# A change to a kernel

A Trainium2 kernel in raw Bass. Each change is traced through the code before it is run; then its result is given, and at the end why.

## The inputs

From the reference program:

~~~python
kernel_name = 'mk_conv_attn_hybrid_d2_conv_nchw256_r2_53d833'
~~~

The reference program's inputs, by name, type and shape:

~~~text
x: float32 [4, 128, 32, 32]
L0_conv_theta_w: float32 [64, 128]
L0_conv_phi_w: float32 [64, 128]
L0_conv_proj_w: float32 [128, 128]
L1_attn_Wk: float32 [128, 128]
L1_attn_bk: float32 [128]
L1_attn_Wq: float32 [128, 128]
L1_attn_bq: float32 [128]
L1_attn_Wv: float32 [128, 128]
L1_attn_bv: float32 [128]
L1_ffn_Wg: float32 [128, 8]
L1_ffn_bg: float32 [8]
L1_ffn_W1: float32 [8, 128, 512]
L1_ffn_b1: float32 [8, 512]
L1_ffn_W2: float32 [8, 512, 128]
L1_ffn_b2: float32 [8, 128]
~~~

## The kernel

This version passes the check below. Parts that the changes do not touch are left out, as marked.

~~~python
import math
from contextlib import ExitStack
import concourse.bass as bass
from concourse import mybir
F32 = mybir.dt.float32
# ... lines 6 to 11 stand in the diff
AX = mybir.AxisListType
P = 128
B = 4
S = 1024
T = S // P
TT = B * T
PAIRS = T // 2
# ... lines 19 to 22 left out
WS = 64.0
HALF = 512
VW = P + 1
CST = 128.0
RK = 0.5 ** (1.0 / 3.0)
TOP = 2.0 ** 15
E = 8
HID = 512
HC = HID // P
TR = 2 * P
CAP = TT * P + TR
CT = CAP // TR
MT = TT
FIRST = 8
SECOND = 8
THIRD = (2 * TT - E) // 2 - FIRST - SECOND
WHOLE = FIRST + SECOND + THIRD
HALVES = 2 * TT + E - 1 - 2 * WHOLE
REST = HALVES + HALVES % 2
# ... lines 42 to 48 stand in the diff
    ds = bass.ds
    with ExitStack() as ctx:
        def sb(name, shape, dt):
            return ctx.enter_context(nc.sbuf_tensor(name, shape, dt))
        def ps(name, shape, dt=F32):
            return ctx.enter_context(nc.psum_tensor(name, shape, dt))
        def sem(name):
            return ctx.enter_context(nc.semaphore(name))
        X = sb("X", [P, B, S], F32)
        X16 = sb("X16", [P, 2, S], F16)
# ... lines 59 to 65 stand in the diff
        VL = sb("VL", [P, 4, T, P], F16)
        EH = sb("EH", [P, 2, T, S], F16)
        EL = sb("EL", [P, 2, T, S], F16)
        E32 = sb("E32", [P, 2, S], F32)
        mx = sb("mx", [P, T], F32)
        mx16 = sb("mx16", [P, 2, PAIRS], F16)
        ident16 = sb("ident16", [P, P], F16)
        ident32 = sb("ident32", [P, P], F32)
        ones16 = sb("ones16", [P, P], F16)
        B2 = sb("B2", [P, P], F16)
        B232 = sb("B232", [P, P], F32)
        pick = sb("pick", [P, E, P], F16)
        W32 = sb("W32", [P, 5, P], F32)
        W16 = sb("W16", [P, 2, 3, 2, P], F16)
# ... lines 80 to 86 stand in the diff
        lnc = sb("lnc", [P, 2], F32)
        lnv = sb("lnv", [P, 2], F32)
# ... lines 89 to 97 left out
        WG16 = sb("WG16", [P, 2, E], F16)
# ... lines 99 to 101 left out
        topf = sb("topf", [P, 2, T], F32)
# ... lines 103 to 108 left out
        picked = sb("picked", [P, E, T], F16)
        tri = sb("tri", [P, P], F16)
# ... lines 111 to 116 left out
        posi = sb("posi", [P, 2, B * T], U32)
        gap = sb("gap", [P, B, T], F32)
# ... lines 119 to 127 stand in the diff
        half_ends = sb("half_ends", [P, MT], F32)
        iotaj = sb("iotaj", [P, max(REST, THIRD)], F32)
# ... lines 130 to 145 left out
        tabf = sb("tabf", [P, 2, WHOLE + REST], F32)
        tabi = sb("tabi", [P, 2, WHOLE + REST], I32)
        padrow = sb("padrow", [P, E], I32)
        ones16f = sb("ones16f", [P, 2 * E], F32)
        W1H = sb("W1H", [P, E * HID], F16)
        W1L = sb("W1L", [P, E * HID], F16)
        QK0 = QK[:].rearrange("p a b c -> p (a b c)")
        W2HL = QK0[:, 0:8 * S].rearrange("p (g k d) -> p g k d", g=E * HC, k=2)
# ... lines 154 to 161 stand in the diff
               for t in (EL0, QK0[:, 8 * S:]) for b in range(t.shape[1] // (2 * TR))]
        yid = sb("yid", [P, Y_BUFS, 2], U32)
        VL0 = VL[:].rearrange("p a t c -> p (a t c)")
# ... lines 165 to 172 stand in the diff
        PR = ps("PR", [P, 2, HALF])
        GR = PV[:, 1, 0:3 * P]
# ... lines 175 to 180 left out
        const_ready = sem("const_ready")
        zero_ready = sem("zero_ready")
        preset = sem("preset")
        vecs = sem("vecs")
# ... lines 185 to 188 left out
        w1_in = sem("w1_in")
        w1_row_in = sem("w1_row_in")
        w1_zeroed = sem("w1_zeroed")
# ... lines 192 to 223 left out
        iotas = sem("iotas")
        tri_zero = sem("tri_zero")
        wexp_in = sem("wexp_in")
        wexp_scaled = sem("wexp_scaled")
# ... lines 228 to 234 left out
        scattered = [sem(f"scattered{c}") for c in range(B)]
# ... lines 236 to 242 left out
        pad_done = sem("pad_done")
        pad_static = sem("pad_static")
# ... lines 245 to 250 stand in the diff
        hl_ready = sem("hl_ready")
        y_full = sem("y_full")
# ... lines 253 to 308 left out
        def rows_half(h):
            return MX[:, h * HALF:(h + 1) * HALF].bitcast(F16)
# ... lines 311 to 331 left out
        def loads_of(j):
            return sum(16 if k < WHOLE else 16 * len(halves(k)) for k in range(j % IN_BUFS, j + 1, IN_BUFS))
        block = ctx.enter_context(nc.Block())
        @block.sync
        def _(sp):
# ... lines 337 to 341 left out
            for j, (w, bias) in enumerate(((Wq, bq), (Wk, bk), (Wv, bv))):
                sp.dma_start(W32[:, 2 + j, :], w).then_inc(b_in, 16)
                sp.dma_start(W0b[:, j, :], w[0, :].partition_broadcast(P)).then_inc(b_in, 16)
            sp.dma_start(Wg32[:], Wg).then_inc(g_in, 16)
            sp.dma_start(Wg0b[:], Wg[0, :].partition_broadcast(P)).then_inc(g_in, 16)
# ... lines 347 to 352 left out
                sp.dma_start(B232[r:r + E, :], b2).then_inc(b2_in, 16)
            def row(m, h):
# ... lines 355 to 369 stand in the diff
                    sp.dma_start(Xw.rearrange("p (e c d) -> p e c d", e=E, c=HC),
                                 W2.rearrange("e (c h) d -> h e c d", c=HC)).then_inc(wexp_in, 16)
                row(m, 0)
# ... lines 373 to 379 stand in the diff
                if m == 1:
# ... lines 381 to 399 stand in the diff
                    k = listed_at(j, q)
                    r = sp.value_load(tabi[0:1, 0, k:k + 1], min_val=0, max_val=2 * E * CT + E - 1)
                    sp.dma_start(tin[:, b, q], zbuf[ds(r * P, P), :]).then_inc(tin_full[b], 16)
            H = T // 2
            def load_outputs(k, first, n):
                y_rows = ybuf[2 * P * first:2 * P * (first + n), :].rearrange("(t p s) c -> p t s c", p=P, s=2)
# ... lines 406 to 411 left out
            def written(tiles_):
                for b in range(Y_BUFS):
# ... lines 414 to 420 stand in the diff
            for j in range(FIRST):
                load_tile(j)
            sp.wait_ge(table_ready, 4)
            sp.wait_ge(scattered[2], 16 * 2 * T)
# ... lines 425 to 432 stand in the diff
                load_tile(j)
# ... lines 434 to 446 left out
        def _(pool):
            nc.gpsimd.memset(ident32[:], 0.0).then_inc(zero_ready, 1)
            pool.wait_ge(zero_ready, 1)
            nc.gpsimd.affine_select(out=ident32[:], in_=ident32[:], compare_op=ALU.not_equal, fill=1.0, base=0,
                                    pattern=[[-1, P]], channel_multiplier=1).then_inc(zero_ready, 1)
# ... lines 452 to 461 stand in the diff
            iot(iotaj[:], [[1, max(REST, THIRD)]], base=0, **kw).then_inc(iotas, 1)
            iot(ecap[:], [[CAP, E]], base=0, **kw).then_inc(iotas, 1)
            iot(ecapt[:], [[CT, E]], base=0, **kw).then_inc(iotas, 1)
            iot(ecaph[:], [[2 * CT, E]], base=0, **kw).then_inc(iotas, 1)
            iot(start[:], [[CAP, E]], base=0, **kw).then_inc(iotas, 1)
            nc.gpsimd.memset(restart[:], 1.0).then_inc(iotas, 1)
# ... lines 468 to 474 stand in the diff
            nc.gpsimd.memset(QK[0:CE, :, 1, :], 0.0).then_inc(preset, 1)
# ... lines 476 to 478 left out
            nc.gpsimd.memset(ZZ[:, :, 0:1], CST).then_inc(preset, 1)
            nc.gpsimd.memset(ZZ[:, :, P:P + 1], 0.0).then_inc(preset, 1)
# ... lines 481 to 487 left out
            def scatter(first, n):
                for k in range(first, first + n):
# ... lines 490 to 496 stand in the diff
            for s in STEPS:
# ... lines 498 to 501 left out
                def normalise(a_, i):
                    n = i + (PAIRS * a_ + 1)
                    t = ds(i * 2 + T * (a_ % B), 2)
                    k = ds(i * 2, 2)
# ... lines 506 to 512 left out
                    nc.gpsimd.tensor_tensor(ZZ[:, t, 1:P], ZC[:, :, 1:P], wide(rstd[:, a_ % 2, k], 1), ALU.mult)
                    nc.gpsimd.tensor_tensor(Z[:, :, 1:P], ZC[:, :, 1:P], wide(rstd[:, a_ % 2, k], 1), ALU.mult).then_inc(zh_ready, 1)
                def split_last(i):
                    pool.wait_ge(z_ready, i + 1)
                    t = T * (a % B) + 2 * i
                    nc.gpsimd.tensor_tensor(ZZ[:, t:t + 2, P + 1:2 * P], (Z, ZC)[i % 2][:, :, 1:P], ZZ[:, t:t + 2, 1:P],
                                            ALU.subtract).then_inc(z_split, 1)
                def split(a_, i):
                    pool.wait_ge(zh_ready, i + (PAIRS * a_ + 1))
                    t = ds(i * 2 + T * (a_ % B), 2)
                    nc.gpsimd.tensor_tensor(ZZ[:, t, P + 1:2 * P], Z[:, :, 1:P], ZZ[:, t, 1:P], ALU.subtract) \
                        .then_inc(z_split, 1)
                def e_low(w, i):
                    pool.wait_ge(sc_free, second_half(i + PAIRS * w, 1) + 2)
                    c = slice(HALF, S)
                    nc.gpsimd.tensor_tensor(EL[:, w % 2, ds(i * 2, 2), c], E32h[1], EH[:, w % 2, ds(i * 2, 2), c],
                                            ALU.subtract).then_inc(e32_free[1], 1)
                def e_low_first(i):
                    pool.wait_ge(sc_free, (2 if isinstance(i, int) and i == 0 else first_half(i, 1)) + 2)
                    c = slice(0, HALF)
                    nc.gpsimd.tensor_tensor(EL[:, 0, ds(i * 2, 2), c], E32h[0], EH[:, 0, ds(i * 2, 2), c],
# ... lines 534 to 541 left out
                    if late is not None:
                        e_low(*late)
# ... lines 544 to 552 stand in the diff
                                                ALU.subtract).then_inc(w1_augmented, 1)
                    pair(0, before)
                    if s == 2:
                        pool.wait_ge(w1_in, 32)
# ... lines 557 to 587 left out
            def put(j):
                b = j % Y_BUFS
                pool.wait_ge(y_ready, j + 1)
                for q in halves(j):
                    nc.gpsimd.indirect_dma_start(
                        out=ybuf, out_offset=bass.IndirectOffsetOnAxis(ap=yid[:, b, q:q + 1], axis=0),
                        in_=y32[b][:, q, :], in_offset=None).then_inc(y_out[b], 16)
# ... lines 595 to 597 left out
        def _(pe):
# ... lines 599 to 604 left out
            for s in STEPS:
# ... lines 606 to 616 left out
                def transposes(i):
# ... lines 618 to 621 left out
                    for h in range(2):
                        for q in range(2):
                            t = i * 2 + (T * (v % B) + q)
                            at = h * 256 + q * P
                            last = mm(o_[:, at:at + P], ZZ[:, ds(t, 1), h * P:(h + 1) * P], ident16[:], True, True)
# ... lines 627 to 629 left out
                def values(i, v=v):
# ... lines 631 to 635 left out
                    for q in range(2):
                        c = i * 256 + q * P
                        o_ = o[:, q * P:(q + 1) * P]
                        mm(o_, xh[:, ds(c, P)], W16[:, lay, 2, 0, :], True, False)
                        mm(o_, xh[:, ds(c, P)], W16[:, lay, 2, 1, :], False, False)
                        last = mm(o_, xl[:, ds(c, P)], W16[:, lay, 2, 0, :], False, True)
                    last.then_inc(pr_full[bank], 1)
                def projected(name, i, v=v):
# ... lines 644 to 647 left out
                    mm(o_, W16[:, lay, j, 0, :], xh[:, ds(i * 256, 256)], True, False)
                    mm(o_, W16[:, lay, j, 0, :], xl[:, ds(i * 256, 256)], False, False)
# ... lines 650 to 900 left out
            FT = [PR[:, h, :].bitcast(F16) for h in range(2)]
            def rows_T(j):
                pe.wait_ge(tin_full[j % IN_BUFS], loads_of(j))
                if j >= 2:
                    pe.wait_ge(zt_ready, j - 1)
# ... lines 906 to 918 left out
            def hidden(j):
# ... lines 920 to 922 left out
                pe.wait_ge(zt_ready, j + 1)
                if j >= 2:
                    pe.wait_ge(hl_ready, j - 1)
                for q in (None,) if j < WHOLE else halves(j):
                    e = expert(j, q)
                    r = slice(0, TR) if q is None else slice(q * P, (q + 1) * P)
                    for c in range(HC):
                        o_ = WIDE[b][:, c * TR:(c + 1) * TR][:, r]
                        w = ds(e * HID + c * P, P)
                        mm(o_, W1H[:, w], zT[:, b, 0, r], True, False)
                        mm(o_, W1H[:, w], zT[:, b, 1, r], False, False)
                        last = mm(o_, W1L[:, w], zT[:, b, 0, r], False, True)
                last.then_inc(h_full, 1)
            def output(j):
# ... lines 937 to 940 left out
                for q in halves(j):
                    if q == 0 or j >= WHOLE:
                        e = expert(j, q)
                        both = [W2HL[:, ds(e * HC + c, 1), :, :] for c in range(HC)]
                        mine = pick[:, ds(e, 1), :]
                    o_ = MX[:, b * HALF + q * TR:b * HALF + (q + 1) * TR]
                    for c in range(HC):
                        k = slice(c * TR + q * P, c * TR + (q + 1) * P)
# ... lines 949 to 972 left out
            for j in range(2, NT):
                if j == FIRST:
                    pe.wait_ge(table_ready, 4)
                if j == FIRST + SECOND:
# ... lines 977 to 1003 left out
        def _(act):
            def cp(o, i_, scale=1.0):
                return nc.scalar.activation(o, i_, ACT.Copy, scale=scale)
            nc.scalar.preload_act_table_set("natural_log_exp_and_others")
            act.wait_ge(wt_full, 1)
            for j in range(2):
                for h in range(2):
                    cp(W16[:, 0, j, 0, CE * h:CE * h + CE], SC[:, 0, CE * j:CE * j + CE], WS)
            cp(W16[:, 0, 2, 0, :], SC[:, 0, P:2 * P], WS).then_inc(w_hi, 1)
            def later_weights():
                act.wait_ge(aug_full, 1)
                cp(WT32[:].rearrange("p a b -> p (a b)"), GR[:, 0:2 * P]).then_inc(aug_copied, 1)
                cp(W16[:, 1, 2, 0, :], W32[:, 4, :], WS)
                cp(WG16[:, 0, :], Wg32[:], WS).then_inc(w_hi, 1)
                act.wait_ge(b2_in, 32)
                act.wait_ge(b2_zeroed, 1)
                for r in (0, 32):
                    cp(B2[r:r + E, :], B232[r:r + E, :], WS).then_inc(b2_high, 1)
            def gram_high():
                act.wait_ge(gram_full, 1)
                cp(W16[:, 1, 0, 0, :], GR[:, 2 * P:3 * P], WS).then_inc(w_hi, 1)
            FT = [PR[:, h, 0:TR].bitcast(F16) for h in range(2)]
# ... lines 1026 to 1032 stand in the diff
                def high_x():
                    if v > 0:
# ... lines 1035 to 1037 left out
                    cp(X16h[:], X[:, v, :]).then_inc(x_hi, 1)
                def residual_stream(v, n):
                    act.wait_ge(mx_full, n)
                    cp(TOK[:, T * v:T * v + T, :], MX[:]).then_inc(mx_free, 1)
# ... lines 1042 to 1048 stand in the diff
                    o = X16 if v >= UNITS else QK[:, slot(v), 2:4, :]
                    cp(o[:, :, ds(i * 256, 256)], rows_product().rearrange("p (h c) -> p h c", h=2)) \
                        .then_inc(pr_free[bank], 1)
                def values(i, v=v):
                    bank, product_ = product(v, "values")
                    act.wait_ge(pr_full[bank], used(v, "values", i) + 1)
                    cp(VH[:, v % 4, ds(i * 2, 2), 0:P], product_, 1 / WS).then_inc(pr_high[bank], 1)
                def projected(name, i, v=v):
                    bank, product_ = product(v, name)
                    act.wait_ge(pr_full[bank], used(v, name, i) + 1)
                    c = ds(i * 256, 256)
                    if name == "queries":
                        cp(QH[:, slot(v), c], product_, 1 / WS).then_inc(pr_high[bank], 1)
                    else:
                        cp(KH[0:CE, slot(v), c], product_[0:CE, :], 1 / WS)
                        cp(KL[CE:P, slot(v), c], product_[CE:P, :], 1 / WS).then_inc(pr_high[bank], 1)
                def exponentials(x, i, p, h):
# ... lines 1066 to 1075 left out
                    nc.scalar.activation(EH[:, x % 2, ds(i * 2 + p, 1), c], SC[:, p, :], ACT.Exp, scale=sc) \
                        .then_inc(sc_free, 1)
                def rstds(a_, i):
                    k = i + (PAIRS * a_ + 1)
                    act.wait_ge(mv_ready, 2 * i + (T * a_ + 2))
                    nc.scalar.activation(lnv[:], mv[:, a_ % 2, ds(i * 2, 2), 1], ACT.Ln, bias=lnc[:, 0:1]) \
# ... lines 1082 to 1122 left out
                def normalise(a_, i):
# ... lines 1124 to 1126 left out
                    for q in range(2):
                        k = 2 * i + q
                        t = T * (a_ % B) + k
                        for o_ in ((Z, ZC)[n % 2][:, q, 1:P], ZZ[:, t, 1:P]):
# ... lines 1131 to 1133 left out
                def turned():
                    for h in range(2):
                        act.wait_ge(mx_full, n_mx + h + 1)
                        c = slice(h * HALF, (h + 1) * HALF)
                        cp(X16[:, :, c], rows_half(h).rearrange("p (k c) -> p k c", k=2)).then_inc(mx_free, 1)
                def second_weights(i):
                    act.wait_ge(wexp_in, 16)
                    g = slice(i * T, (i + 1) * T)
                    cp(W2HL[:, g, 0, :], Xg[:, g, :], WS).then_inc(wexp_scaled, 1)
# ... lines 1143 to 1185 left out
                def residual_half(w, h):
                    act.wait_ge(tok_full, 2 * (w - 1) + h + 1)
                    t = T * w + h * PAIRS
                    cp(TOK[:, t:t + PAIRS, :], PV[:, 1, :]).then_inc(tok_free, 1)
# ... lines 1190 to 1234 left out
            def gelu(j):
# ... lines 1236 to 1239 left out
                nc.scalar.activation(h_, h_, ACT.Gelu, scale=1 / WS).then_inc(h_ready, 1)
# ... lines 1241 to 1243 left out
                cp(high, h_).then_inc(hh_ready, 1)
# ... lines 1245 to 1251 left out
            def second_results(k):
                act.wait_ge(y_in[k], 16)
                for t in range(PAIRS * k, PAIRS * (k + 1)):
                    y = yin[t // T][:, t % T, 1, :]
                    last = cp(y, y, WT[:, 1, t:t + 1])
                last.then_inc(y_scaled, 1)
            def result(k):
                act.wait_ge(o_full, k + 1)
                c = slice(k % 2 * HALF, (k % 2 + 1) * HALF)
                cp(X[:, k // 2, c], WIDE[k // 2 % 2][:, c]).then_inc(o_ready, 1)
# ... lines 1262 to 1266 left out
            for k in range(2 * (B - 1) - 2, 2 * B):
                result(k)
# ... lines 1269 to 1282 stand in the diff
            nc.vector.memset(bases[:, 2 * E:], float(2 * E * CT))
            nc.vector.memset(rec[:], 0.0).then_inc(mx_free, 1)
# ... lines 1285 to 1288 left out
            nc.vector.memset(nt[:], 0.0).then_inc(pr_free[0], 1)
            nc.vector.memset(r0[:], 0.0).then_inc(pr_free[1], 1)
            nc.vector.memset(mv[:], 0.0).then_inc(pr_free[2], 1)
            nc.vector.memset(nt2[:], 0.0).then_inc(pv_free, 2)
            nc.vector.memset(rstd[:], 0.0).then_inc(z_split, 1)
            dve.wait_ge(w_hi, 1)
            for j in range(2):
                for h in range(2):
                    w = W16[:, 0, j, :, CE * h:CE * h + CE]
                    nc.vector.scalar_tensor_tensor(out=w[:, 1, :], in0=SC[:, 0, CE * j:CE * j + CE], scalar=WS,
                                                   in1=w[:, 0, :], op0=ALU.mult, op1=ALU.subtract)
            nc.vector.scalar_tensor_tensor(out=W16[:, 0, 2, 1, :], in0=SC[:, 0, P:2 * P], scalar=WS,
                                           in1=W16[:, 0, 2, 0, :], op0=ALU.mult, op1=ALU.subtract).then_inc(w_ready, 1)
            def augment():
                dve.wait_ge(vecs, 2)
                dve.wait_ge(b_in, 16 * 9)
                nc.vector.scalar_tensor_tensor(out=W32[:, 2:5, :], in0=W0b[:], scalar=nvec[:, 0:1],
                                               in1=W32[:, 2:5, :], op0=ALU.mult, op1=ALU.add)
                dve.wait_ge(g_in, 48)
                nc.vector.scalar_tensor_tensor(out=Wg32[:], in0=Wg0b[:], scalar=nvec[:, 0:1], in1=Wg32[:],
                                               op0=ALU.mult, op1=ALU.add).then_inc(vecs, 1)
                dve.wait_ge(vecs, 3)
                nc.vector.tensor_scalar(Wg32[:], Wg32[:], svec[:, 0:1], None, ALU.mult)
                nc.vector.tensor_scalar(W32[:, 2:5, :], W32[:, 2:5, :], svec[:, 0:1], None, ALU.mult) \
                    .then_inc(augmented, 1)
            def later_weights():
                dve.wait_ge(w_hi, 3)
                for o, i_ in ((W16[:, 1, 0, :, :], GR[:, 2 * P:3 * P]), (W16[:, 1, 2, :, :], W32[:, 4, :])):
                    nc.vector.scalar_tensor_tensor(out=o[:, 1, :], in0=i_, scalar=WS, in1=o[:, 0, :], op0=ALU.mult,
                                                   op1=ALU.subtract).then_inc(w_ready, 1)
                nc.vector.scalar_tensor_tensor(out=WG16[:, 1, :], in0=Wg32[:], scalar=WS, in1=WG16[:, 0, :],
                                               op0=ALU.mult, op1=ALU.subtract).then_inc(w_ready, 1)
                dve.wait_ge(b2_high, 2)
                r = slice(32, 32 + E)
# ... lines 1323 to 1329 stand in the diff
                links += 1
                instruction.then_inc(chain, 1)
                dve.wait_ge(chain, links)
            def tops(c):
# ... lines 1334 to 1338 left out
                    nc.vector.max_index(topi[:, t, :], top[:, t, :], lg[:, t, :])
                nc.vector.tensor_tensor(gap[:, c, :], top[:, :, 1], top[:, :, 0], ALU.subtract).then_inc(gap_ready, 1)
# ... lines 1341 to 1347 stand in the diff
                link(last)
                nc.vector.tensor_tensor(picked[:], hot[:, 0], hot[:, 1], ALU.add).then_inc(picked_ready, 1)
            def weigh(part, t):
                dve.wait_ge(egap_ready, part)
                link(nc.vector.tensor_scalar(den[:, t], egap[:, t], 1.0, WS, ALU.add, ALU.mult))
                link(nc.vector.reciprocal(WT[:, 0, t], den[:, t]))
                link(nc.vector.tensor_tensor(WT[:, 1, t], egap[:, t], WT[:, 0, t], ALU.mult))
            def place(c):
# ... lines 1356 to 1359 left out
                link(nc.vector.tensor_tensor_scan(flat(befo), sums_[:, E * T - 1:2 * E * T - 1], flat(restart), 0.0,
                                                  ALU.add, ALU.mult))
                link(nc.vector.tensor_tensor(rank_base[:], befo[:], start[:].unsqueeze(2).to_broadcast([P, E, T]),
                                             ALU.add))
                nc.vector.tensor_tensor(flat(rows), sums_[:, 0:E * T], flat(rank_base), ALU.add)
                last = nc.vector.tensor_tensor(start[:], rank_base[:, :, T - 1],
                                               sums_[:, E * T:].rearrange("p (e t) -> p e t", e=E)[:, :, T - 1], ALU.add)
# ... lines 1367 to 1386 left out
            def segment_ends(segs):
                link(nc.vector.tensor_tensor_scan(ends[:, 0:segs], ones16f[:, 0:segs], tiles[:, 0:segs], 0.0, ALU.mult,
                                                  ALU.add))
# ... lines 1390 to 1398 left out
            def summed_past(at, n, segs):
                link(nc.vector.reduce_sum(tabf[:, 1, at:at + n], by_tile(past_at, n, segs), AX.X))
            def summed_jumps(at, n, segs):
                link(nc.vector.reduce_sum(tabf[:, 0, at:at + n], by_tile(jump_at, n, segs), AX.X))
            def listed(at, n, segs):
                j0 = slice(at, at + n)
                nc.vector.scalar_tensor_tensor(out=tabi[:, 0, j0], in0=tabf[:, 0, j0], scalar=bases[:, 0:1],
                                               in1=iotaj[:, 0:n], op0=ALU.add, op1=ALU.add).then_inc(table_ready, 1)
                if segs > E:
                    link(nc.vector.scalar_tensor_tensor(out=tabf[:, 1, j0], in0=by_tile(past_at, n, segs)[:, :, E - 1],
                                                        scalar=float(-E), in1=tabf[:, 1, j0], op0=ALU.mult,
                                                        op1=ALU.add))
                nc.vector.tensor_scalar(tabi[:, 1, j0], tabf[:, 1, j0], float(E - 1), None, ALU.min) \
                    .then_inc(table_ready, 1)
            def not_done(until_=takes[:, 0:E], k=0):
                link(nc.vector.tensor_tensor(bases[:, k:k + E], ecapt[:], done[:], ALU.add))
                link(nc.vector.tensor_tensor(tiles[:, k:k + E], until_, done[:], ALU.subtract))
            def taken(n, segs=E):
# ... lines 1417 to 1419 left out
                for k in range(0, segs, E):
                    link(nc.vector.tensor_tensor(done[:], done[:], takes[:, k:k + E], ALU.add))
            def third_tiles():
                link(nc.vector.tensor_tensor(until[:], touched_tiles[:], whole_tiles[:], ALU.min))
                not_done(until[:])
                link(nc.vector.tensor_tensor(bases[:, E:2 * E], ecapt[:], until[:], ALU.add))
                link(nc.vector.tensor_tensor(tiles[:, E:2 * E], whole_tiles[:], until[:], ALU.subtract))
            def last_halves():
                link(nc.vector.tensor_scalar(done[:], done[:], 2.0, None, ALU.mult))
                link(nc.vector.tensor_tensor(until[:], done[:], touched[:], ALU.max))
                link(nc.vector.tensor_tensor(bases[:, 0:E], ecaph[:], done[:], ALU.add))
                link(nc.vector.tensor_tensor(tiles[:, 0:E], until[:], done[:], ALU.subtract))
                link(nc.vector.tensor_tensor(bases[:, E:2 * E], ecaph[:], until[:], ALU.add))
                link(nc.vector.tensor_tensor(tiles[:, E:2 * E], total[:], until[:], ALU.subtract))
            for s in STEPS:
# ... lines 1435 to 1446 left out
                def values(i):
                    bank, product_ = product(v, "values")
                    dve.wait_ge(pr_high[bank], highs(v, "values", i) + 1)
                    low(VL[:, v % 4, ds(i * 2, 2), :], product_.rearrange("p (t c) -> p t c", c=P),
                        VH[:, v % 4, ds(i * 2, 2), 0:P]).then_inc(pr_free[bank], 1)
                def queries(i):
                    bank, product_ = product(v, "queries")
                    dve.wait_ge(pr_high[bank], highs(v, "queries", i) + 1)
                    c = ds(i * 256, 256)
                    r_ = slice(CE if v < B else 0, P)
                    low(QL[r_, slot(v), c], product_[r_, :], QH[r_, slot(v), c]).then_inc(pr_free[bank], 1)
                def keys(i):
                    bank, product_ = product(v, "keys")
                    dve.wait_ge(pr_high[bank], highs(v, "keys", i) + 1)
                    c = ds(i * 256, 256)
# ... lines 1462 to 1467 left out
                def scaled(h):
# ... lines 1469 to 1471 left out
                    nc.vector.tensor_scalar(mx16[:, h, :], mx[:, PAIRS * h:PAIRS * (h + 1)],
                                            -1.0 / (TOP if m < B else CST), None, ALU.mult).then_inc(mx_scaled, 1)
# ... lines 1474 to 1477 left out
                def e_low(i):
# ... lines 1479 to 1481 left out
                    nc.vector.tensor_tensor(EL[:, u % 2, ds(i * 2, 2), c], E32h[0], EH[:, u % 2, ds(i * 2, 2), c],
# ... lines 1483 to 1492 left out
                def residual(i, p):
                    k = i * 2 + (T * a + p)
                    t = ds(i * 2 + (T * (a % B) + p), 1)
                    dve.wait_ge(rec_ready, k + 1)
                    nc.vector.scalar_tensor_tensor(out=TOK[:, t, :], in0=PV[:, p, 0:P], scalar=rec[:, 0:1],
                                                   in1=TOK[:, t, :], op0=ALU.mult, op1=ALU.add).then_inc(pv_free, 1)
                def statistics(i, p):
                    nc.vector.bn_stats(stats[:, p, :], TOK[:, ds(i * 2 + (T * (a % B) + p), 1), :]) \
# ... lines 1501 to 1506 left out
                def newton_slope(a_, i):
                    dve.wait_ge(newton, i * 3 + (3 * PAIRS * a_ + 1))
                    nc.vector.scalar_tensor_tensor(out=nt2[:], in0=mv[:, a_ % 2, 2 * i:2 * i + 2, 1], scalar=EPS,
                                                   in1=nt[:], op0=ALU.add, op1=ALU.mult).then_inc(newton, 1)
# ... lines 1511 to 1521 left out
                def split(a_, i):
# ... lines 1523 to 1525 left out
                    nc.vector.tensor_tensor(ZZ[:, t:t + 2, P + 1:2 * P], (Z, ZC)[n % 2][:, :, 1:P], ZZ[:, t:t + 2, 1:P],
                                            ALU.subtract).then_inc(z_split, 1)
                def logits_whole():
# ... lines 1529 to 1534 left out
                    nc.vector.tensor_scalar(LG[:, v % 2], product_.rearrange("p (t e) -> p t e", e=E), 1 / WS, None,
                                            ALU.mult).then_inc(read, 1)
                    dve.wait_ge(read, n + (1 if s > UNITS else 2))
                def second_weights(i):
                    dve.wait_ge(wexp_scaled, PAIRS + (i + 2) % PAIRS + 1)
                    g = slice(i * T, (i + 1) * T)
                    nc.vector.scalar_tensor_tensor(out=W2HL[:, g, 1, :], in0=Xg[:, g, :], scalar=WS,
                                                   in1=W2HL[:, g, 0, :], op0=ALU.mult, op1=ALU.subtract) \
                        .then_inc(wexp_lo, 1)
                def first_weights(i):
# ... lines 1545 to 1551 stand in the diff
                routed = v is not None and v >= UNITS and not whole(v)
                def pair(i, before):
# ... lines 1554 to 1603 left out
                    if u == UNITS - 1 and i == PAIRS - 1:
                        counted_tiles(takes[:, 0:E], ALU.is_ge, TR, TR)
                def first_sums():
                    summed_past(0, FIRST, E)
                    summed_jumps(0, FIRST, E)
# ... lines 1609 to 1631 left out
                    if i > 0:
                        split(a, i - 1)
# ... lines 1634 to 1639 stand in the diff
                    statistics(0, 0)
                    sums(0, 1)
# ... lines 1642 to 1653 left out
                    segments_past(FIRST, E)
                    segment_jumps(FIRST, E)
# ... lines 1656 to 1660 left out
                    listed(0, FIRST, E)
                    last_unit_pair(2)
                    taken(FIRST)
# ... lines 1664 to 1707 left out
                nc.vector.tensor_tensor(low_, h_, high, ALU.subtract).then_inc(hl_ready, 1)
            def output(j):
# ... lines 1710 to 1721 stand in the diff
            def first_result(t):
                return nc.vector.scalar_tensor_tensor(out=TOK[:, t, :], in0=yin[t // T][:, t % T, 0, :],
                                                      scalar=WT[:, 0, t:t + 1], in1=TOK[:, t, :], op0=ALU.mult,
                                                      op1=ALU.add)
            def mix_half(k):
# ... lines 1727 to 1733 left out
                nc.vector.tensor_tensor(TOK[:, t, :], TOK[:, t, :], yin[k // 2][:, at, 1, :], ALU.add) \
                    .then_inc(summed, PAIRS)
                dve.wait_ge(summed, PAIRS * (k + 1))
            def mix_quarter(k):
# ... lines 1738 to 1741 left out
                for t in (t0, t0 + 1):
                    dve.wait_ge(mixed, t - (B - 1) * T + 1)
                    nc.vector.scalar_tensor_tensor(out=TOK[:, t, :], in0=yin[B - 1][:, t % T, 1, :],
                                                   scalar=WT[:, 1, t:t + 1], in1=TOK[:, t, :], op0=ALU.mult,
                                                   op1=ALU.add).then_inc(summed, 1)
            second_weights(1)
            counted_tiles(takes[:, 0:E], ALU.is_ge, TR, TR)
            counted_tiles(touched[:], ALU.is_gt, 0, P)
            counted_tiles(touched_tiles[:], ALU.is_gt, 0, TR)
# ... lines 1751 to 1753 left out
            for j in range(NT):
# ... lines 1755 to 1765 left out
                if j == 2:
                    summed_past(FIRST, SECOND, E)
                    summed_jumps(FIRST, SECOND, E)
                    listed(FIRST, SECOND, E)
                if j == 3:
                    taken(SECOND)
                if j == 4:
                    counted_tiles(whole_tiles[:], ALU.is_gt, P, TR)
# ... lines 1774 to 1780 left out
                if j == 7:
                    summed_past(FIRST + SECOND, THIRD, 2 * E)
                    summed_jumps(FIRST + SECOND, THIRD, 2 * E)
                    listed(FIRST + SECOND, THIRD, 2 * E)
# ... lines 1785 to 1809 left out
_SHAPES = {"x": (B, P, S), "L1_attn_bk": (1, P), "L1_attn_bq": (1, P), "L1_attn_bv": (1, P),
           "L1_ffn_bg": (1, E), "L1_ffn_b1": (1, E * HID), "L1_ffn_b2": (E, P)}
# ... lines 1812 to 1826 left out
~~~

## The check

Each version is built for the chip and then run in the instruction-level simulator with its race detector on. The run must end, and the outputs must be finite and agree with the reference within bounds. A version can fail by a data race, a semaphore race, a deadlock, NaN or inf, wrong values, a read of memory that it has not written, or a refusal by the build. The simulator fills memory that was never written with NaN and refuses most reads of bytes that still belong to an earlier tile.

## Change 1, to the kernel above

~~~diff
--- before.py
+++ after.py
@@ -6,6 +6,7 @@
 F16 = mybir.dt.float16
 BF16 = mybir.dt.bfloat16
 I32 = mybir.dt.int32
+I16 = mybir.dt.int16
 U32 = mybir.dt.uint32
 ALU = mybir.AluOpType
 ACT = mybir.ActivationFunctionType
@@ -42,7 +43,7 @@
 NT = WHOLE + REST // 2
 EARLY = WHOLE + E // 2
 ROW = 2 * P + 4
-PADS = E + E
+SENT = 2 * P
 IN_BUFS = 8
 Y_BUFS = 24
 def build(nc, x, theta_w, phi_w, proj_w, Wk, bk, Wq, bq, Wv, bv, Wg, bg, W1, b1, W2, b2, out):
@@ -59,7 +60,7 @@
         X16h, X16l = (X16[:, j] for j in range(2))
         TOK = sb("TOK", [P, TT, P], F32)
         ZZ = sb("ZZ", [P, TT, ROW], F16)
-        ZN = ZZ[:, :, 2 * P:ROW].bitcast(I32)
+        first_of, row_of = (ZZ[:, :, k].bitcast(I16) for k in (P, 2 * P))
         QK = sb("QK", [P, 3, 4, S], F16)
         QH, QL, KH, KL = (QK[:, :, j, :] for j in range(4))
         VH = sb("VH", [P, 4, T, VW], F16)
@@ -80,7 +81,7 @@
         W0b = sb("W0b", [P, 3, P], F32)
         WT32 = sb("WT32", [P, 2, P], F32)
         nvec = sb("nvec", [P, 1], F32)
-        svec = sb("svec", [P, 2], F32)
+        svec = sb("svec", [P, 1], F32)
         rec = sb("rec", [P, 1], F32)
         stats = sb("stats", [P, 2, 6], F32)
         mv = sb("mv", [P, 2, T, 2], F32)
@@ -119,9 +120,12 @@
         egap = sb("egap", [P, B * T], F32)
         den = sb("den", [P, B * T], F32)
         spare = sb("spare", [P, 1], F32)
+        spare2 = sb("spare2", [P, 1], F32)
+        svec1 = sb("svec1", [P, 1], F32)
         WT = sb("WT", [P, 2, TT], F32)
-        padid = sb("padid", [P, PADS, 2], I32)
-        zer = sb("zer", [P, 2 * P], F16)
+        token_row = sb("token_row", [P, TT], I32)
+        pad_row = sb("pad_row", [P, 1], I32)
+        pad = sb("pad", [P, SENT], F16)
         EH0, EH1 = (EH[:, j].rearrange("p a b -> p (a b)") for j in range(2))
         EL0, EL1 = (EL[:, j].rearrange("p a b -> p (a b)") for j in range(2))
         E32h = [E32[:, h].rearrange("p (t n) -> p t n", t=2) for h in range(2)]
@@ -154,8 +158,8 @@
         W10b = [t[:].bitcast(F32) for t in (W1H, W1L)]
         Xw = X[:].rearrange("p a b -> p (a b)")
         Xg = Xw.rearrange("p (g d) -> p g d", g=E * HC)
-        tin = EH0[:, 0:IN_BUFS * 2 * ROW].rearrange("p (b q r) -> p b q r", q=2, r=ROW)
-        zT = EH0[:, IN_BUFS * 2 * ROW:IN_BUFS * 2 * ROW + 4 * TR].rearrange("p (b h r) -> p b h r", b=2, h=2)
+        tin = EH0[:, 0:IN_BUFS * 2 * SENT].rearrange("p (b q r) -> p b q r", q=2, r=SENT)
+        zT = EH0[:, IN_BUFS * 2 * SENT:IN_BUFS * 2 * SENT + 4 * TR].rearrange("p (b h r) -> p b h r", b=2, h=2)
         hh, hl = (EH1[:, at:at + 2 * HC * TR].rearrange("p (b r) -> p b r", b=2)
                   for at in (4 * TR, 4 * TR + 2 * HC * TR))
         y32 = [t.bitcast(F32)[:, TR * b:TR * (b + 1)].rearrange("p (q c) -> p q c", q=2)
@@ -165,8 +169,8 @@
         half = EL1.shape[1] // 2
         yin = [t.bitcast(F32).rearrange("p (t s c) -> p t s c", t=T, s=2)
                for t in (EL1[:, 0:half], EL1[:, half:], VL0, EH0[:, half:])]
-        zbuf = nc.dram_tensor("zbuf", [E * CAP + E * P, ROW], F16, kind="Internal").ap()
-        ybuf = nc.dram_tensor("ybuf", [2 * TT * P + PADS * P, P], F32, kind="Internal").ap()
+        zbuf = nc.dram_tensor("zbuf", [E * CAP + E * P, SENT], F16, kind="Internal").ap()
+        ybuf = nc.dram_tensor("ybuf", [2 * TT * P + P, P], F32, kind="Internal").ap()
         SC = ps("SC", [P, 2, HALF])
         MX = ps("MX", [P, S])
         PV = ps("PV", [P, 2, HALF])
@@ -245,6 +249,7 @@
         tin_full = [sem(f"tin_full{b}") for b in range(IN_BUFS)]
         zt_full = sem("zt_full")
         zt_ready = sem("zt_ready")
+        zt_preset = sem("zt_preset")
         h_full = sem("h_full")
         h_ready = sem("h_ready")
         hh_ready = sem("hh_ready")
@@ -355,15 +360,15 @@
                 sp.wait_ge(mx_scaled, 2 * m + h + 1)
                 sp.dma_start(QL[0:1, slot(m), h * HALF:(h + 1) * HALF], mx16[:, h, :]).then_inc(row_in[h], 16)
             def expert_first_rows():
+                sp.wait_ge(w1_zeroed, 2)
                 for e in range(E):
-                    sp.dma_start(W10b[e // PAIRS][:, e % PAIRS * HID:(e % PAIRS + 1) * HID],
-                                 W1[e, 0, :].partition_broadcast(P)).then_inc(w1_row_in, 16)
+                    sp.dma_start(W10b[e // PAIRS][0:P - 1, e % PAIRS * HID:(e % PAIRS + 1) * HID],
+                                 W1[e, 0, :].partition_broadcast(P - 1)).then_inc(w1_row_in, 16)
             def unused_tiles():
-                sp.wait_ge(iotas, 7)
+                sp.wait_ge(iotas, 9)
                 unused = zbuf[E * CAP:, :].rearrange("(n p) r -> n p r", p=P)
                 for n in range(E):
-                    sp.dma_start(unused[n, :, 0:2 * P], zer[:]).then_inc(pad_static, 16)
-                    sp.dma_start(unused[n, :, 2 * P:ROW], padid[:, E + n].bitcast(F16)).then_inc(pad_static, 16)
+                    sp.dma_start(unused[n], pad[:]).then_inc(pad_static, 16)
             for m in range(UNITS):
                 if m == UNITS - 1:
                     sp.wait_ge(wexp_lo, PAIRS)
@@ -373,7 +378,8 @@
                 if m == 2:
                     sp.wait_ge(x_lo, B)
                     sp.wait_ge(mx_full, mx_base(1) + 1)
-                    sp.dma_start(Xw.rearrange("p (e h) -> p e h", e=E), W1.rearrange("e d h -> d e h")).then_inc(w1_in, 16)
+                    sp.dma_start(Xw[0:P - 1].rearrange("p (e h) -> p e h", e=E),
+                                 W1.rearrange("e d h -> d e h")[1:P]).then_inc(w1_in, 16)
                 row(m, 1)
                 if m == 0:
                     expert_first_rows()
@@ -381,19 +387,17 @@
                     unused_tiles()
                 if m == 2:
                     sp.wait_ge(w1_in, 16)
-                    sp.dma_start(Xw[0:1], b1).then_inc(w1_in, 16)
-            def pad(e):
+                    sp.dma_start(Xw[P - 1:P], b1).then_inc(w1_in, 16)
+            def pad_after(e):
                 r = sp.value_load(padrow[0:1, e:e + 1], min_val=e * CAP, max_val=e * CAP + TT * P)
-                rows_ = zbuf[ds(r, P), :]
-                sp.dma_start(rows_[:, 0:2 * P], zer[:]).then_inc(pad_done, 16)
-                sp.dma_start(rows_[:, 2 * P:ROW], padid[:, e].bitcast(F16)).then_inc(pad_done, 16)
+                sp.dma_start(zbuf[ds(r, P), :], pad[:]).then_inc(pad_done, 16)
             def load_tile(j):
                 b = j % IN_BUFS
                 if j >= IN_BUFS:
                     sp.wait_ge(y_ready, j - IN_BUFS + 1)
                 if j < WHOLE:
                     r = sp.value_load(tabi[0:1, 0, j:j + 1], min_val=0, max_val=E * CT - 1)
-                    sp.dma_start(tin[:, b], zbuf[ds(r * TR, TR), :].rearrange("(q p) r -> p q r", q=2)) \
+                    sp.dma_start(tin[:, b], zbuf[ds(r * TR, TR), :].rearrange("(p q) r -> p q r", q=2)) \
                         .then_inc(tin_full[b], 16)
                     return
                 for q in halves(j):
@@ -414,7 +418,7 @@
                     n = sum(len(halves(j)) for j in range(b, tiles_, Y_BUFS))
                     if n:
                         sp.wait_ge(y_out[b], 16 * n)
-            sp.wait_ge(pad_static, 16 * 2 * E)
+            sp.wait_ge(pad_static, 16 * E)
             sp.wait_ge(table_ready, 2)
             for c in range(2):
                 sp.wait_ge(scattered[c], 16 * 2 * T)
@@ -425,8 +429,8 @@
             sp.wait_ge(pad_ready, 1)
             for j in range(FIRST, FIRST + SECOND):
                 load_tile(j)
-                pad(j - FIRST)
-            sp.wait_ge(pad_done, 16 * 2 * E)
+                pad_after(j - FIRST)
+            sp.wait_ge(pad_done, 16 * E)
             sp.wait_ge(table_ready, 6)
             sp.wait_ge(scattered[3], 16 * 2 * T)
             for j in range(FIRST + SECOND, WHOLE):
@@ -452,10 +456,19 @@
             pool.wait_ge(zero_ready, 2)
             nc.gpsimd.tensor_copy(ident16[:], ident32[:]).then_inc(const_ready, 1)
             iot = nc.gpsimd.iota
-            iot(ZN[:, :, 0], [[2 * P, TT]], base=0, channel_multiplier=2).then_inc(iotas, 1)
-            nc.gpsimd.memset(padid[:, :, 1], 2 * E).then_inc(iotas, 1)
-            iot(padid[:, :, 0], [[P, PADS]], base=2 * TT * P - 1, channel_multiplier=1).then_inc(iotas, 1)
-            nc.gpsimd.memset(zer[:], 0.0).then_inc(iotas, 1)
+            for t in W10b:
+                nc.gpsimd.memset(t[96:P, :], 0.0).then_inc(w1_zeroed, 1)
+            iot(token_row[:], [[2 * P, TT]], base=0, channel_multiplier=2).then_inc(iotas, 1)
+            iot(pad_row[:], [[1, 1]], base=2 * TT * P - 1, channel_multiplier=1).then_inc(iotas, 1)
+            nc.gpsimd.memset(pad[:], 0.0).then_inc(iotas, 1)
+            nc.gpsimd.memset(svec1[:], WS).then_inc(iotas, 1)
+            pool.wait_ge(iotas, 4)
+            nc.gpsimd.affine_select(out=svec1[:], in_=svec1[:], compare_op=ALU.not_equal, fill=WS / CST, base=1 - P,
+                                    pattern=[[0, 1]], channel_multiplier=1).then_inc(iotas, 1)
+            nc.gpsimd.memset(pad[:, P - 1:P].bitcast(I16), 2 * E).then_inc(iotas, 1)
+            nc.gpsimd.tensor_copy(pad[:, SENT - 1:SENT].bitcast(I16), pad_row[:]).then_inc(iotas, 1)
+            nc.gpsimd.tensor_copy(row_of, token_row[:]).then_inc(iotas, 1)
+            nc.gpsimd.memset(spare2[:], 0.0).then_inc(iotas, 1)
             kw = dict(channel_multiplier=0, allow_small_or_imprecise_dtypes=True)
             iot(iota_e[:], [[1, E], [0, T]], base=0, **kw).then_inc(iotas, 1)
             iot(half_ends[:], [[P, MT]], base=0, **kw).then_inc(iotas, 1)
@@ -468,7 +481,7 @@
             nc.gpsimd.memset(ones16f[:], 1.0).then_inc(iotas, 1)
             nc.gpsimd.memset(tri[:], 1.0).then_inc(tri_zero, 1)
             pool.wait_ge(tri_zero, 1)
-            pool.wait_ge(iotas, 13)
+            pool.wait_ge(iotas, 18)
             nc.gpsimd.affine_select(out=tri[:], in_=tri[:], compare_op=ALU.is_gt, fill=0.0, base=0,
                                     pattern=[[1, P]], channel_multiplier=-1).then_inc(iotas, 1)
             nc.gpsimd.memset(restart[:, :, 0:1], 0.0).then_inc(iotas, 1)
@@ -490,7 +503,7 @@
                     t, q = divmod(k, 2)
                     nc.gpsimd.indirect_dma_start(
                         out=zbuf, out_offset=bass.IndirectOffsetOnAxis(ap=posi[:, q, t:t + 1], axis=0),
-                        in_=ZZ[:, t, :], in_offset=None).then_inc(scattered[t // T], 16)
+                        in_=ZZ[:, t, 1:1 + SENT], in_offset=None).then_inc(scattered[t // T], 16)
             IN_UNIT = 4
             pool.wait_ge(x_hi, 2)
             nc.gpsimd.tensor_tensor(X16l[:], X[:, 1, :], X16h[:], ALU.subtract).then_inc(x_lo, 1)
@@ -544,9 +557,6 @@
                 if s < UNITS - 1:
                     if s == 1:
                         pool.wait_ge(w1_row_in, 16 * E)
-                        for t in W10b:
-                            nc.gpsimd.memset(t[0:1, :], 0.0).then_inc(w1_zeroed, 1)
-                        pool.wait_ge(w1_zeroed, 2)
                     def expert_rows(i):
                         c = slice(i * S, (i + 1) * S)
                         nc.gpsimd.tensor_tensor(Xw[:, c], Xw[:, c], W10b[i // 2][:, i % 2 * S:(i % 2 + 1) * S],
@@ -1026,7 +1036,10 @@
             def rows_T(j):
                 act.wait_ge(zt_full, j + 1)
                 r = slice(0, len(halves(j)) * P)
-                cp(zT[:, j % 2, :, r], FT[j % 2].rearrange("p (h r) -> p h r", h=2)[:, :, r]).then_inc(zt_ready, 1)
+                if j == 0:
+                    act.wait_ge(zt_preset, 2)
+                cp(zT[0:P - 1, j % 2, :, r], FT[j % 2].rearrange("p (h r) -> p h r", h=2)[0:P - 1, :, r]) \
+                    .then_inc(zt_ready, 1)
             for s in STEPS:
                 u, a, m, v = roles(s)
                 n_mx = mx_pairs(s)
@@ -1042,7 +1055,7 @@
                 def first_weights(i):
                     act.wait_ge(w1_augmented, HIGH_AFTER[i])
                     c = slice(i * S, (i + 1) * S)
-                    cp(W1H[:, c], Xw[:, c], svec[:, 1:2]).then_inc(wexp_scaled, 1)
+                    cp(W1H[:, c], Xw[:, c], svec1[:]).then_inc(wexp_scaled, 1)
                 def transposed(i):
                     bank, product_ = product(v, "rows")
                     act.wait_ge(pr_full[bank], used(v, "rows", i) + 1)
@@ -1269,14 +1282,12 @@
         @block.vector
         def _(dve):
             nc.vector.memset(nvec[:], -1.0)
-            nc.vector.memset(svec[:, 0:1], 1.0)
-            nc.vector.memset(svec[:, 1:2], WS).then_inc(vecs, 1)
+            nc.vector.memset(svec[:], 1.0).then_inc(vecs, 1)
             nc.vector.memset(ones16[:], 1.0).then_inc(const_ready, 1)
             nc.vector.memset(B2[:], 0.0).then_inc(b2_zeroed, 1)
             dve.wait_ge(vecs, 1)
             nc.vector.memset(nvec[0:1, :], 0.0)
-            nc.vector.memset(svec[0:1, 0:1], 1.0 / CST)
-            nc.vector.memset(svec[0:1, 1:2], WS / CST).then_inc(vecs, 1)
+            nc.vector.memset(svec[0:1], 1.0 / CST).then_inc(vecs, 1)
             nc.vector.memset(VH[:, :, :, P:VW], 1.0)
             nc.vector.memset(done[:], 0.0)
             nc.vector.memset(bases[:, 0:2 * E], float(E * CT))
@@ -1323,7 +1334,7 @@
                 nc.vector.scalar_tensor_tensor(out=B2[r, :], in0=B232[r, :], scalar=WS, in1=B2[r, :], op0=ALU.mult,
                                                op1=ALU.subtract).then_inc(b2_ready, 1)
             dve.wait_ge(const_ready, 2)
-            dve.wait_ge(iotas, 15)
+            dve.wait_ge(iotas, 20)
             links = 0
             def link(instruction):
                 nonlocal links
@@ -1341,7 +1352,7 @@
                 link(nc.vector.memset(spare[:], 0.0))
                 link(nc.vector.tensor_copy(topf[:], topi[:, :, 0:2].rearrange("p t s -> p s t")))
             def picks(c):
-                nc.vector.tensor_copy(ZN[:, T * c:T * c + T, 1], topf[:, 0, :])
+                nc.vector.tensor_copy(first_of[:, T * c:T * c + T], topf[:, 0, :])
                 for q in range(2):
                     last = nc.vector.tensor_tensor(hot[:, q], iota_e[:],
                                                    topf[:, q:q + 1, :].to_broadcast([P, E, T]), ALU.is_equal)
@@ -1545,7 +1556,7 @@
                     dve.wait_ge(wexp_scaled, i + 1)
                     dve.wait_ge(w1_augmented, LOW_AFTER[i])
                     c = slice(i * S, (i + 1) * S)
-                    nc.vector.scalar_tensor_tensor(out=W1L[:, c], in0=Xw[:, c], scalar=svec[:, 1:2], in1=W1H[:, c],
+                    nc.vector.scalar_tensor_tensor(out=W1L[:, c], in0=Xw[:, c], scalar=svec1[:], in1=W1H[:, c],
                                                    op0=ALU.mult, op1=ALU.subtract).then_inc(wexp_lo, 1)
                 on_a, on_m, on_u, on_v = (r is not None for r in (a, m, u, v))
                 first_before = pair_before(s)
@@ -1634,6 +1645,8 @@
                 if s == UNITS:
                     for part in (newton_square, newton_slope, newton_end, shift):
                         part(*first_before)
+                    for h in range(2):
+                        nc.vector.memset(zT[96:P, :, h, :], (CST, 0.0)[h]).then_inc(zt_preset, 1)
                     sums(0, 0)
                     residual(0, 0)
                     written(0, 0)
@@ -1710,12 +1723,12 @@
                 b = j % Y_BUFS
                 if j >= Y_BUFS:
                     dve.wait_ge(y_out[b], 32 * (j // Y_BUFS))
-                words = tin[:, j % IN_BUFS, :, 2 * P:ROW].bitcast(I32)
+                first_, row_ = (tin[:, j % IN_BUFS, :, k].bitcast(I16) for k in (P - 1, SENT - 1))
                 n = len(halves(j))
                 for r in (slice(0, 2),) if j < WHOLE else [slice(q, q + 1) for q in halves(j)]:
                     k = listed_at(j, r.start)
-                    nc.vector.scalar_tensor_tensor(out=yid[:, b, r], in0=words[:, r, 1], scalar=tabf[:, 1, k:k + 1],
-                                                   in1=words[:, r, 0], op0=ALU.not_equal, op1=ALU.add)
+                    nc.vector.scalar_tensor_tensor(out=yid[:, b, r], in0=first_[:, r], scalar=tabf[:, 1, k:k + 1],
+                                                   in1=row_[:, r], op0=ALU.not_equal, op1=ALU.add)
                 dve.wait_ge(y_full, j + 1)
                 sums = MX[:, (j % 2) * HALF:(j % 2 + 1) * HALF].rearrange("p (q k d) -> p q d k", q=2, k=2)
                 nc.vector.reduce_sum(y32[b][:, 0:n, :], sums[:, 0:n], AX.X).then_inc(y_ready, 1)
~~~

### Trace

1. The diff, hunk by hunk.
- `I16` and `SENT = 256` added, `PADS` removed.
- `ZN` (I32) replaced by I16 views `first_of` (ZZ column 128) and `row_of` (column 256).
- `svec` shrinks to one column; new `svec1`, `spare2`, `token_row`, `pad_row`, `pad` [128, 256]; `padid` and `zer` go.
- `tin` rows are 256 wide; `zT` moves in `EH0` from 4160 to 4096; `zbuf` is 256 wide; `ybuf` has 128 pad rows; new semaphore `zt_preset`.
- Sync: `W10b` loads cover partitions 0..126 behind `w1_zeroed`; W1 rows 1..127 go to partitions 0..126, `b1` to 127; one pad DMA per expert; whole tiles load as `(p q)`; pad waits halve.
- GpSimd: new setup block, `iotas` recounted, scatter sends `ZZ[:, t, 1:257]`, old `W10b` memsets removed.
- ScalarE: `rows_T` writes partitions 0..126 behind `zt_preset`; `svec1` as scale.
- VectorE: `svec`, `iotas` 20, `first_of`, `svec1`, `zT` presets at `s == UNITS`, I16 operands for `yid`.

2. `iotas` counts. The old block made 4 increments, then 9 (iota_e, half_ends, iotaj, ecap, ecapt, ecaph, start, restart, ones16f): 13, then 15. The new block makes 9: 9 + 9 = 18, then 20. Both new constants agree. `pool.wait_ge(iotas, 4)` is met by exactly four increments, as nothing later issues before it. It orders the memsets of `pad` and `svec1` and both iotas before the `affine_select` and the copies. `sp.wait_ge(iotas, 9)`: the last writes of `pad` are increments 6 and 7, two below the count, with the `spare2` memset as ninth. Readers of `svec1`: VectorE is behind `iotas` 20; ScalarE waits on `w1_augmented`, raised by GpSimd after its wait for 18.

3. `svec1`. With `base=1 - P`, the expression is partition − 127, zero only at partition 127, which gets `WS / CST` = 0.5. The others keep 64. This matches `b1` at partition 127.

4. `W10b`. The memsets cover 96..127 and raise `w1_zeroed` to 2. The sync wait puts the loads of 0..126 after them, so partition 127 stays zero. GpSimd still waits `w1_row_in` 128 before `expert_rows`, which orders the memsets before that read through the sync queue. The removed block took only the `w1_zeroed` wait, now on sync. The memsets stand before any cross-engine wait on GpSimd, so no cycle forms. The W1 and `b1` loads write disjoint partitions and give `w1_in` 32.

5. Row layout. Sent column c is ZZ column c + 1. Sent 0..126 are high features 1..127, sent 127 is `first_of`, 128..254 are low features, 255 is `row_of`. The index words transpose onto partition 127, which ScalarE no longer copies. The preset supplies 128 (high) and 0 (low), and 128 × 0.5 × b1 = 64 × b1, as before. The transposes pass through `FT`, an F16 view of PSUM; their lines (906 to 918) are left out, so the handling of the index bits cannot be traced.

6. I16 ranges. `token_row` tops at 256 × 31 + 254 = 8190, `pad_row` at 8191 + 127 = 8318. Both fit. A pad row has first = 16, which differs from a table value at most 15 or so, giving `yid` 8192..8319 in a `ybuf` of 8320 rows. All pad tiles now share those 128 rows: several `put` scatters write the same DRAM rows on different `y_out` semaphores. Within one DMA the indices repeat only if two partitions carry pad rows of the same original partition. With `(p q)`, half q takes rows 2p + q, distinct pad partitions. Across DMAs, the passing code also lets unused tiles and shared pad rows repeat in principle, so that proves nothing here; the printed lines show no wait between `put(j)` and `put(j + 1)`. Two unordered writes to the pad rows are possible, and their content is never read.

7. `first_of` against the preset. `nc.gpsimd.memset(ZZ[:, :, P:P + 1], 0.0).then_inc(preset, 1)` writes column 128 in setup; `picks(c)` now writes the same column on VectorE, much later, after the logits that need the transposed `ZZ[:, t, 128:256]`. TensorE reads that column in `transposes`; `picks(c)` follows the logits of unit c, which come from those rows, so the read precedes the write. `link(last)` then `picked_ready` order the copy before the positions the scatter uses.

8. The `zT` preset. `zT` is `EH0[:, 4096:5120]`, that is `EH[:, 0, 4, :]`: buffer 0, tile 4, all 1024 columns. The memsets write partitions 96..127 at the start of `s == UNITS`. `EH[:, x % 2]` holds exponentials of unit x. The table code treats `u == UNITS - 1` as the last scoring step, and `EL1`, `EL0`, `EH0`, `EH1` are all reused in the expert stage. With UNITS = 8 (two layers of B, from `m < B` and `v < B`), unit 7 uses buffer 1 and unit 6 uses buffer 0. At `s == UNITS` the block runs `sums(0, 0)`, `residual(0, 0)` for the last unit a = 7, after the newton and shift parts of `first_before`, the last pair of unit 6.

9. Are the accesses to buffer 0 finished? TensorE reads `EH[:, 0]` of unit 6 for its value products. VectorE's `residual` waits `rec_ready` for each tile of a = 6 in step 7, behind those products, so TensorE's reads and ScalarE's writes come earlier. One more reader exists: GpSimd's `e_low(w, i)` reads `EH[:, w % 2, ds(i * 2, 2), 512:1024]`, sometimes `late`. It writes `EL`, which the last value products of unit 6 need, so it precedes those too. VectorE's own `e_low` of unit 6 lies two steps back. `roles(s)` is left out; on the printed lines this closes.

10. The preset against `rows_T`. ScalarE waits `zt_preset` 2 at j = 0 and then overwrites 96..126 of both buffers in later trips; partition 127 survives. `hidden(j)` waits `zt_ready` j + 1, behind that wait. `yin[3]` is `EH0[:, 4096:]` (`half` = 8192 / 2), which covered `zT` at 4160 before and covers it now; the overlap is old and its loads (in 406 to 411 and 434 to 446) are left out. `tin` now ends at 4096, clear of it.

11. Pad counts: eight DMAs give 128 for `pad_static` and for `pad_done`, as waited. `(p q)` applies only to whole tiles, and `yid` comes from the same `tin` slot, so rows stay matched. Memsets start at partition 96; the ScalarE copy spans 0..126; all I16 operands are SBUF at 2-byte offsets, which meets the alignment rule on the Trainium skill page SBUF — State Buffer. SBUF growth is small.

12. Weighing. No fault is certain on every schedule. Possible, in order: unordered scatters onto the shared pad rows of `ybuf`, then the preset over `EH[:, 0, 4]`. The riskiest new access is that preset, closed by `dve.wait_ge(rec_ready, k + 1)` on the old side and `act.wait_ge(zt_preset, 2)` on the new. The forecast is a pass, with a data race as the main risk.

Verdict before the run: it passes the check (chance of passing: 62 in 100).

### Result

The version failed with a data race.

~~~text
RaceCondition: Serialization hazard (Pool instruction with Q7 core 6 writing SBUF partitions 96-111 then Pool instruction with Q7 core 0 writing SBUF partitions 96-111): the earlier instruction is Pool instruction #8 and engine Pool is only synchronized with Pool instructions through #7 when the current instruction issues; two Q7 cores both reading, or both writing, the same 16 SBUF partitions at the same time can corrupt data and hang the Pool engine (seen on trn2 hardware). Make the Pool engine wait for the earlier instruction's completion before it issues the current one.
Earlier instruction:
I-1174 :  PL TensorCopy wait:S[zero_ready]>=2 out=[dt.float16@ident16_set:[[128, 128], [1, 128]]] in=[dt.float32@ident32_set:[[128, 128], [1, 128]]]  update:S[const_ready]++1
Current instruction:
I-1175 :  PL Memset out=[dt.float32@W1H_set+196608:[[2048, 32], [1, 2048]]] mode=Const constant=0  update:S[w1_zeroed]++1
~~~

## Trying a fix

The message names `tensor_copy(ident16[:], ident32[:])` (I-1174, all 128 partitions, core 6 writing 96-111) and the first `nc.gpsimd.memset(t[96:P, :], 0.0)` (I-1175). Cores are counted from the operand's start partition, so the memset's core 0 writes 96-111. Pool waited only for `zero_ready` 2, which covers the instructions up to #7, not copy #8. The change moved and widened these memsets: the old ones covered `t[0:1, :]`, whose core 0 matches. The same slip follows at once: `iot(token_row[:], ...)` covers 128 partitions with no wait after memsets starting at 96. A repair can order both boundaries or restore one core mapping. Clearing all of `t` does the latter; the `W10b` loads already wait for `w1_zeroed` 2, so they overwrite partitions 0 to 126 afterwards.

~~~diff
--- before.py
+++ after.py
@@ -458,5 +458,5 @@
             iot = nc.gpsimd.iota
             for t in W10b:
-                nc.gpsimd.memset(t[96:P, :], 0.0).then_inc(w1_zeroed, 1)
+                nc.gpsimd.memset(t[:, :], 0.0).then_inc(w1_zeroed, 1)
             iot(token_row[:], [[2 * P, TT]], base=0, channel_multiplier=2).then_inc(iotas, 1)
             iot(pad_row[:], [[1, 1]], base=2 * TT * P - 1, channel_multiplier=1).then_inc(iotas, 1)
~~~

With both memsets starting at partition 0, each core keeps its own 16 partitions from the copy through the memsets to the iotas. No count or space total changes, and partition 127 of `W10b` stays zero. The loads remain behind `w1_zeroed` 2. The remaining risk is a fault hidden by this early stop: shared pad rows in `ybuf`, the `zT` preset over `EH`, or left-out transpose lines. A pass is more likely than not. Chance of passing: 72 in 100.

The patched version failed with a data race.

~~~text
RaceCondition: Single-core race (core 0)
WRITE(ybuf) without proper synchronization with prior op WRITE(ybuf) that updates y_out17 to 16, but this WRITE only waited on y_out17 >= 0. Both are SDMA packets (numbered per (queue, engine) ring, over the whole run, in the order their producers registered them): prior is packet #98 on SWDGE queue 0 (qPoolDynamic) engine 14; current is packet #120 on SWDGE queue 0 (qPoolDynamic) engine 12: different SDMA engines of one queue, and nothing but a waited semaphore orders packets across engines. Remedy: wait the earlier DMA's semaphore before issuing the later one, or keep every packet of one des [cut]
[cut]
~~~

### A second try, on top of the first

The first fault is gone; another that it hid now shows. Two scatter packets write `ybuf`: prior #98 (engine 14, raising `y_out17` to 16) and current #120 (engine 12), which waited only for `y_out17` 0. Formerly `padid` gave pad tile n the rows from 8191 + 128n + p, sixteen disjoint ranges. The change keeps one `pad_row` of 8191 + p for every expert's pad and every unused tile, so pads in two tiles name the same rows. Tile 17 likely holds one set; `put` waits for no earlier scatter. Step 6 found this but weighed it as possible only. A repair must order the scatters or separate their rows. Separate rows need no new waits: a two-column `tail` per pad tile carries its I16 row, at most 10238, or 10239 after the added one, inside the restored 10240 rows.

~~~diff
--- before.py
+++ after.py
@@ -44,4 +44,5 @@
 EARLY = WHOLE + E // 2
 ROW = 2 * P + 4
+PADS = E + E
 SENT = 2 * P
 IN_BUFS = 8
@@ -125,5 +126,6 @@
         WT = sb("WT", [P, 2, TT], F32)
         token_row = sb("token_row", [P, TT], I32)
-        pad_row = sb("pad_row", [P, 1], I32)
+        pad_row = sb("pad_row", [P, PADS], I32)
+        tail = sb("tail", [P, PADS, 2], F16)
         pad = sb("pad", [P, SENT], F16)
         EH0, EH1 = (EH[:, j].rearrange("p a b -> p (a b)") for j in range(2))
@@ -171,5 +173,5 @@
                for t in (EL1[:, 0:half], EL1[:, half:], VL0, EH0[:, half:])]
         zbuf = nc.dram_tensor("zbuf", [E * CAP + E * P, SENT], F16, kind="Internal").ap()
-        ybuf = nc.dram_tensor("ybuf", [2 * TT * P + P, P], F32, kind="Internal").ap()
+        ybuf = nc.dram_tensor("ybuf", [2 * TT * P + PADS * P, P], F32, kind="Internal").ap()
         SC = ps("SC", [P, 2, HALF])
         MX = ps("MX", [P, S])
@@ -369,5 +371,6 @@
                 unused = zbuf[E * CAP:, :].rearrange("(n p) r -> n p r", p=P)
                 for n in range(E):
-                    sp.dma_start(unused[n], pad[:]).then_inc(pad_static, 16)
+                    sp.dma_start(unused[n, :, 0:SENT - 2], pad[:, 0:SENT - 2]).then_inc(pad_static, 16)
+                    sp.dma_start(unused[n, :, SENT - 2:SENT], tail[:, E + n, :]).then_inc(pad_static, 16)
             for m in range(UNITS):
                 if m == UNITS - 1:
@@ -391,5 +394,7 @@
             def pad_after(e):
                 r = sp.value_load(padrow[0:1, e:e + 1], min_val=e * CAP, max_val=e * CAP + TT * P)
-                sp.dma_start(zbuf[ds(r, P), :], pad[:]).then_inc(pad_done, 16)
+                rows_ = zbuf[ds(r, P), :]
+                sp.dma_start(rows_[:, 0:SENT - 2], pad[:, 0:SENT - 2]).then_inc(pad_done, 16)
+                sp.dma_start(rows_[:, SENT - 2:SENT], tail[:, e, :]).then_inc(pad_done, 16)
             def load_tile(j):
                 b = j % IN_BUFS
@@ -419,5 +424,5 @@
                     if n:
                         sp.wait_ge(y_out[b], 16 * n)
-            sp.wait_ge(pad_static, 16 * E)
+            sp.wait_ge(pad_static, 16 * 2 * E)
             sp.wait_ge(table_ready, 2)
             for c in range(2):
@@ -431,5 +436,5 @@
                 load_tile(j)
                 pad_after(j - FIRST)
-            sp.wait_ge(pad_done, 16 * E)
+            sp.wait_ge(pad_done, 16 * 2 * E)
             sp.wait_ge(table_ready, 6)
             sp.wait_ge(scattered[3], 16 * 2 * T)
@@ -460,5 +465,6 @@
                 nc.gpsimd.memset(t[:, :], 0.0).then_inc(w1_zeroed, 1)
             iot(token_row[:], [[2 * P, TT]], base=0, channel_multiplier=2).then_inc(iotas, 1)
-            iot(pad_row[:], [[1, 1]], base=2 * TT * P - 1, channel_multiplier=1).then_inc(iotas, 1)
+            iot(pad_row[:], [[P, PADS]], base=2 * TT * P - 1, channel_multiplier=1).then_inc(iotas, 1)
+            nc.gpsimd.memset(tail[:], 0.0)
             nc.gpsimd.memset(pad[:], 0.0).then_inc(iotas, 1)
             nc.gpsimd.memset(svec1[:], WS).then_inc(iotas, 1)
@@ -467,5 +473,5 @@
                                     pattern=[[0, 1]], channel_multiplier=1).then_inc(iotas, 1)
             nc.gpsimd.memset(pad[:, P - 1:P].bitcast(I16), 2 * E).then_inc(iotas, 1)
-            nc.gpsimd.tensor_copy(pad[:, SENT - 1:SENT].bitcast(I16), pad_row[:]).then_inc(iotas, 1)
+            nc.gpsimd.tensor_copy(tail[:, :, 1].bitcast(I16), pad_row[:]).then_inc(iotas, 1)
             nc.gpsimd.tensor_copy(row_of, token_row[:]).then_inc(iotas, 1)
             nc.gpsimd.memset(spare2[:], 0.0).then_inc(iotas, 1)
~~~

Every pad tile again owns 128 `ybuf` rows, so no two scatters should meet, and the addresses match those of the passing kernel. `iotas` keeps its nine increments; the `tail` memset precedes the fourth. Each pad semaphore reaches 256, as now waited. `pad_row` and `tail` add 124 bytes per partition. Open risks are SBUF space, the four-byte `tail` transfers and the index bits in the left-out transposes. A pass is likelier than not. Chance of passing: 77 in 100.

The patched version passed the check.

The runs confirm both repairs: after the first, the core hazard no longer stopped the run, and the second version passed; the patched version was not run on a chip. The message as printed does not name the rows that packets #98 and #120 wrote; that they were shared pad rows is borne out by the pass, since the second patch gives new rows to pad rows alone. The patch cures both faults without added waits. It gives up the single pad DMA per tile and the 128-row pad area of `ybuf`. "`put` waits for no earlier scatter" holds only below tile 24: from there `y_ready` follows `dve.wait_ge(y_out[b], 32 * (j // Y_BUFS))`, the same slot's earlier scatters.

## Why change 1 failed

Two Q7 cores must not both write, or both read, the same 16 partitions at once, even in different tensors. That rule is the message's; the Trainium skill page GPSIMD Engine Reference states that consecutive Pool instructions are no barrier between cores. Before the change, the small memsets started at partition 0, like the GpSimd operands printed around them, so each core kept its own partitions. The message says such pairs can corrupt data and hang the engine, as seen on trn2; no chip run of this kernel is shown.

The second fault has another rule: two DMA writes to the same bytes on different SDMA engines need the earlier one's completion waited for before the later one is issued, since, as the message puts it, nothing but a waited semaphore orders packets across engines, even within one queue. Data that nobody reads is no exemption for the check. Before the change, distinct pad ranges made such a wait unnecessary.

The trace in hindsight. Step 4 stopped short at a sentence that is true: "The memsets stand before any cross-engine wait on GpSimd, so no cycle forms." It tested the memsets against the sync loads and for deadlock, never against their neighbours on GpSimd. Step 11 noted "Memsets start at partition 96" as mere legality. Neither asked whether GpSimd instructions on different tensors can conflict, and step 12 named the `zT` preset the riskiest new access. Its "No fault is certain on every schedule" is false: no wait stands between the copy to `ident16` and the memset on any schedule.

Step 6 had the second fault in hand: it saw the shared rows and the missing wait, then set them aside because "their content is never read". Its claim that the passing code also lets shared pad rows repeat has no support in the printed lines: the old `padid` iota, `[[P, PADS]]`, gave each of the 16 pad blocks its own 128 rows of `ybuf`. The first run stopped in setup, so this race showed only once the first was mended. The counts 18 and 20 stand unchanged in the patched version, which passed with the `zT` preset in place.

To carry over. When a GpSimd compute instruction is added, moved or given another start partition, check it against every GpSimd compute instruction, earlier or later, that no completion wait or explicit drain separates from it. If the start partitions differ, so that different Q7 cores both write, or both read, the same 16 partitions, even in another tensor, a completion wait or an explicit drain must stand between them. When a change makes several scatters share rows that were distinct, ask for a wait between those scatters, or keep the rows distinct as the passing patch does, even if nobody reads the rows.
